# A change to a kernel

A Trainium2 kernel in raw Bass. Each change is traced through the code before it is run; then its result is given, and at the end why.

## The inputs

From the reference program:

~~~python
kernel_name = 'mk_vit_tower_postln_d1_tok_img768_r4_e30c38'
~~~

The reference program's inputs, by name, type and shape:

~~~text
x: float32 [16, 3, 96, 96]
L0_tok_W_emb: float32 [768, 192]
L0_tok_b_emb: float32 [192]
L0_tok_pos_embedding: float32 [1, 37, 192]
L0_tok_cls_token: float32 [1, 1, 192]
L0_attn_Wq: float32 [12, 192, 16]
L0_attn_Wk: float32 [12, 192, 16]
L0_attn_Wv: float32 [12, 192, 16]
L0_attn_bq: float32 [12, 16]
L0_attn_bk: float32 [12, 16]
L0_attn_bv: float32 [12, 16]
L0_attn_Wo: float32 [192, 192]
L0_attn_bo: float32 [192]
L0_ffn_Wr: float32 [192, 8]
L0_ffn_br: float32 [8]
L0_ffn_Wgu: float32 [8, 192, 384]
L0_ffn_bgu: float32 [8, 384]
L0_ffn_Wd: float32 [8, 192, 192]
L0_ffn_bd: float32 [8, 192]
~~~

## The kernel

This version passes the check below. Parts that the changes do not touch are left out, as marked.

~~~python
from contextlib import ExitStack
import concourse.bass as bass
from concourse import mybir
F32 = mybir.dt.float32
F32R = mybir.dt.float32r
BF16 = mybir.dt.bfloat16
U32 = mybir.dt.uint32
ALU = mybir.AluOpType
ACT = mybir.ActivationFunctionType
AX_X = mybir.AxisListType.X
P = 128
IMAGES, SEQ, D = 16, 37, 192
TOKENS = IMAGES * SEQ
HALF = TOKENS // 2
DB = D - P
PATCH_DIM = 768
CHUNKS = PATCH_DIM // P
HEADS, HD = 12, 16
PAIRS, MEMBERS = IMAGES // 2, 2
QG = 3
QH = HEADS // QG
VG = 4
VH = HEADS // VG
VW = 64
PAIR_TOKENS = MEMBERS * SEQ
SCORES = HEADS * SEQ
KEYS = VH * SEQ
EXPERTS, INNER = 8, 192
FT = EXPERTS * INNER // P
TILES = 5
PADDED = TILES * P
LAST = TOKENS - (TILES - 1) * P
PARTS = [(0, 2), (2, 5)]
X_RING = 4
LOTS = 6
TL = FT // LOTS
LOT_GU = TL * P
LOT = 4 * LOT_GU + TL * D
PIECES = 2 * LOTS
PIECE = LOT // 2
STAGES = 4
ATT_SCALE = 0.25
ALPHA, LIMIT, EPS = 1.702, 7.0, 1e-5
MASKED = -1e37
_COLS = [("pos_a", SEQ), ("pos_b", SEQ), ("bemb_a", 1), ("bemb_b", 1), ("cls_a", 1), ("cls_b", 1),
# ... lines 46 to 48 left out
COL = {}
_at = 0
for _name, _n in _COLS:
    COL[_name] = (_at, _at + _n)
    _at += _n
SMALL = _at
def part_range(part):
    a, b = PARTS[part]
    return a * P, min(b * P, TOKENS) - a * P
def build_program(nc, x_t, w_emb, small, w_qk, w_v, w_o, sel, w_experts, out):
    with ExitStack() as ctx:
        def sb(stack, name, shape, dt=F32):
            return stack.enter_context(nc.sbuf_tensor(name, shape, dt))
        def sem(name):
            return ctx.enter_context(nc.semaphore(name))
        sm = sb(ctx, "sm", [P, SMALL])
# ... lines 65 to 95 left out
        zeros_bf = sb(ctx, "zeros_bf", [P, 512], BF16)
        stage = sb(ctx, "stage", [P, STAGES, PIECE])
        with ExitStack() as early:
            x_hi = sb(early, "x_hi", [P, X_RING, TOKENS], F32R)
            x_lo = sb(early, "x_lo", [P, X_RING, TOKENS], F32R)
            x_raw = sb(early, "x_raw", [P, CHUNKS, TOKENS])
            we_raw = sb(early, "we_raw", [P, CHUNKS, D])
            we_sb = sb(early, "we_sb", [P, CHUNKS, 2 * D], F32R)
            sel_raw = sb(early, "sel_raw", [40, FT * P])
            wqk_raw = sb(early, "wqk_raw", [P, 2, 2, D])
            wv_raw = sb(early, "wv_raw", [P, 2, D])
        experts_hi = sb(ctx, "experts_hi", [P, LOTS, LOT], F32R)
        experts_lo = sb(ctx, "experts_lo", [P, LOTS, LOT], F32R)
        ctx_t = sb(ctx, "ctx_t", [P, 2, PADDED])
        with ExitStack() as att:
            keys = sb(att, "keys", [P, QG, PAIRS, QH, SEQ])
            values = sb(att, "values", [KEYS, MEMBERS, PAIRS, VG, VW])
            queries = sb(att, "queries", [P, QG, PAIRS, PAIR_TOKENS])
            rep = [sb(att, f"rep_{n}", [P, IMAGES, VH, SEQ], F32R) for n in ("ahi", "alo", "bst")]
            wv_hi = sb(att, "wv_hi", [P, 2, D], F32R)
            wv_lo = sb(att, "wv_lo", [P, 2, D], F32R)
            with ExitStack() as proj:
                wqk_hi = sb(proj, "wqk_hi", [P, 2, 2, QG, 3 * DB], F32R)
                wqk_lo = sb(proj, "wqk_lo", [P, 2, 2, QG, 3 * DB], F32R)
                h_ahi = sb(proj, "h_ahi", [P, TOKENS], F32R)
                h_alo = sb(proj, "h_alo", [P, TOKENS], F32R)
                h_bst = sb(proj, "h_bst", [P, TOKENS], F32R)
            shifted = sb(att, "shifted", [PAIR_TOKENS, 2, SCORES])
            expd = sb(att, "expd", [PAIR_TOKENS, 2, SCORES])
            probs = sb(att, "probs", [PAIR_TOKENS, 2, SCORES])
            probs_t = sb(att, "probs_t", [KEYS, 2, VG, PAIR_TOKENS])
            top_score = sb(att, "top_score", [PAIR_TOKENS, 2, HEADS])
            prob_sum = sb(att, "prob_sum", [PAIR_TOKENS, 2, HEADS])
            prob_inv = sb(att, "prob_inv", [PAIR_TOKENS, 2, HEADS])
            NMAX = part_range(1)[1]
            GU_RING, RING = 5, 5
            gate = sb(att, "gate", [P, GU_RING, NMAX])
# ... lines 133 to 142 left out
        bank = [ctx.enter_context(nc.psum_tensor(f"bank{i}", [P, 512], F32)) for i in range(8)]
# ... lines 144 to 150 left out
        zeros_done = sem("zeros_done")
        zero_fill = sem("zero_fill")
        pool_zero = sem("pool_zero")
        prep_done = sem("prep_done")
        const_done, const_hi_done, const_lo_done = (
            sem(n) for n in ("const_done", "const_hi_done", "const_lo_done"))
        x_hi_done, x_lo_done = sem("x_hi_done"), sem("x_lo_done")
        we_hi_done, we_lo_done = sem("we_hi_done"), sem("we_lo_done")
        emb_chunk, emb_done = sem("emb_chunk"), sem("emb_done")
        res_b_part, res_done, h_hi_done, h_lo_done = sem("res_b_part"), sem("res_done"), sem("h_hi_done"), sem("h_lo_done")
        wqk_hi_done, wqk_lo_done = sem("wqk_hi_done"), sem("wqk_lo_done")
        qk_ps, q_done, k_done = (sem(n) for n in ("qk_ps", "q_done", "k_done"))
        rep_done, v_ps, v_done = sem("rep_done"), sem("v_ps"), sem("v_done")
        scores_ps, top_done, shift_done, exp_done = (
            sem(n) for n in ("scores_ps", "top_done", "shift_done", "exp_done"))
        sum_done, inv_done, probs_done = sem("sum_done"), sem("inv_done"), sem("probs_done")
        probs_ps, probs_t_done, ctx_ps, ctx_done = (
            sem(n) for n in ("probs_ps", "probs_t_done", "ctx_ps", "ctx_done"))
        y_ps, stats_done, mv_done, std_done, rstd_done, h1_done = (
            sem(n) for n in ("y_ps", "stats_done", "mv_done", "std_done", "rstd_done", "h1_done"))
        h1t_ps, h1_hi_done, h1_lo_done = sem("h1t_ps"), sem("h1_hi_done"), sem("h1_lo_done")
# ... lines 172 to 182 left out
        y2_done, stats2_done, mv2_done, std2_done, rstd2_done, result_done = (
            sem(n) for n in ("y2_done", "stats2_done", "mv2_done", "std2_done", "rstd2_done", "result_done"))
        def col(name, rows=P):
            a, b = COL[name]
            return sm[0:rows, a:b]
        def router_weights():
            return sm[:, COL["wr_a"][0]:COL["wr_b"][1]].rearrange("d (r e) -> d r e", r=2)
        units = [(part, t) for part in range(2) for t in range(FT)]
        UNITS = len(units)
        SPREAD = (2, 2, (8, 16))
        HIDDEN = (4, 4, (8, 13, 18))
        LO = (5, 5, (9, 14, 19))
        DOWN = (6, 6, (10, 15, 20))
        def due(u, step):
            lag, first, sooner = step
            def upto(v):
                return min(UNITS, v + 1 - lag + sum(v >= c for c in sooner)) if v >= first else 0
            return range(upto(u - 1), upto(u))
        GLU_ON_DVE = 2
        LAST_STEP = UNITS + DOWN[0] - len(DOWN[2])
        FIRST_PART_DOWN = next(u for u in range(LAST_STEP) if FT - 1 in due(u, DOWN))
        def tiles_down(u):
            return sum(PARTS[part][1] - PARTS[part][0] for part, _ in units[:u + 1])
        def acc(i):
            rows = LAST if i == TILES - 1 else P
            j = i if i < 2 else 0
            return bank[DOWN_BANK[i]][0:rows, j * D:(j + 1) * D]
        def expert_weights(t, half):
            at = (t % TL) * P
            return [slice((2 * r + half) * LOT_GU + at, (2 * r + half) * LOT_GU + at + P) for r in range(2)]
        def down_weights(t):
            at = 4 * LOT_GU + (t % TL) * D
            return slice(at, at + D)
        QK_BANK = (5, 6, 7, 4, 0, 1)
        SCORES_BANK, VALUES_BANK, PROBS_BANK, CTX_BANK = (6, 7), (4, 2), 5, 3
        Y_BANK = (0, 1, 7, 5, 3)
        H1T_BANK = ((2, 0), (5, 7))
        ROUTER_BANK = (4, 5)
        GATE_BANK, UP_BANK = (0, 2), (1, 6)
        DOWN_BANK = (4, 4, 5, 7, 4)
        def spread_bank(u):
            return 7 if 3 <= u < FT and u % 2 else 3
        WARM_UP = 9
        POSITIONS = 16
        def slots(t, half):
            return t.rearrange("d (m p k) -> d p m k", m=MEMBERS, p=PAIRS)[:, 4 * half:4 * half + 4]
        def qk_bank(g, w):
            return bank[QK_BANK[2 * g + 1 - w]][:, 0:HALF].rearrange("d (p k) -> d p k", p=PAIRS)
        def by_pair(t):
            return t.rearrange("d (p m k) -> d p m k", p=PAIRS // 2, m=MEMBERS)
        block = ctx.enter_context(nc.Block())
        @block.sync
        def _(sp):
            sp.dma_start(we_raw[:, 0, :], w_emb[:, 0, :]).then_inc(we_first_in, 16)
            for c in range(CHUNKS):
                sp.dma_start(x_raw[:, c, :], x_t[:, c, :]).then_inc(x_in[c], 16)
                if c == 0:
                    sp.dma_start(we_raw[:, 1:, :], w_emb[:, 1:, :]).then_inc(we_in, 16)
            sp.dma_start(wqk_raw[:], w_qk).then_inc(wqk_in, 16)
            sp.dma_start(sm[:], small).then_inc(small_in, 16)
            sp.dma_start(wv_raw[:], w_v).then_inc(wv_in, 16)
            sp.dma_start(sel_raw[:], sel).then_inc(sel_in, 16)
            for k in range(PIECES):
                if k >= STAGES:
                    sp.wait_ge(split_done, k - STAGES + 1)
                sp.dma_start(stage[:, k % STAGES, :], w_experts[:, k // 2, k % 2 * PIECE:(k % 2 + 1) * PIECE])\
                    .then_inc(stage_in[k], 16)
                if k == STAGES - 1:
                    sp.dma_start(wo_sb[:], w_o).then_inc(wo_in, 16)
            def store(n, a, b):
                sp.dma_start(out[a * P:b * P, :].rearrange("(i t) d -> t i d", t=P), result[:, a:b, :])\
                    .then_inc(out_done[n], 16)
            sp.wait_ge(result_done, 2)
            store(0, 0, 2)
            sp.wait_ge(last_done, 1)
            sp.dma_start(out[(TILES - 1) * P:TOKENS, :], result[0:LAST, TILES - 1, :]).then_inc(out_done[1], 16)
            sp.wait_ge(result_done, 4)
            store(2, 2, 4)
            for n in range(3):
                sp.wait_ge(out_done[n], 16)
        @block.gpsimd
        def _(pool):
            pool.memset(wqk_hi[:].bitcast(F32), 0.0).then_inc(pool_zero, 1)
            for c in range(CHUNKS):
                pool.wait_ge(we_first_in if c == 0 else we_in, 16)
                pool.tensor_scalar(we_sb[:, c, 0:D], we_raw[:, c, :], 1.0, 1.0, ALU.mult, ALU.mult)\
                    .then_inc(we_hi_done, 1)
                pool.wait_ge(we_hi_done, c + 1)
                pool.tensor_tensor(we_sb[:, c, 2 * P:3 * P], we_raw[:, c, 0:P], we_sb[:, c, 0:P].bitcast(F32),
                                   ALU.subtract).then_inc(we_lo_done, 1)
                pool.tensor_tensor(we_sb[:, c, D:2 * P], we_raw[:, c, P:D], we_sb[:, c, P:D].bitcast(F32),
                                   ALU.subtract).then_inc(we_lo_done, 1)
            pool.wait_ge(wqk_in, 16)
            pool.wait_ge(pool_zero, 1)
            pool.wait_ge(zero_fill, 1)
            for r in range(2):
                for w in range(2):
                    dst = wqk_hi[:, w, r, :, DB:2 * DB]
                    src = wqk_raw[:, w, r, :].rearrange("p (g c) -> p g c", g=QG)
                    pool.tensor_scalar(dst, src, 1.0, 1.0, ALU.mult, ALU.mult).then_inc(wqk_hi_done, 1)
                    pool.wait_ge(wqk_hi_done, 2 * r + w + 1)
                    pool.tensor_tensor(wqk_lo[:, w, r, :, DB:2 * DB], src, dst.bitcast(F32),
                                       ALU.subtract).then_inc(wqk_lo_done, 1)
            pool.memset(queries[:], 0.0).then_inc(pool_zero, 1)
            needs = ((2, 0), (2, 2), (4, 4))
            for dst, src, (hi, lo) in zip(rep, (h_ahi, h_alo, h_bst), needs):
                pool.wait_ge(h_hi_done, hi)
                if lo:
                    pool.wait_ge(h_lo_done, lo)
                view = src[:].bitcast(F32).rearrange("d (s k) -> d s k", s=IMAGES)
                pool.tensor_scalar(dst[:], view.unsqueeze(2).broadcast_to([P, IMAGES, VH, SEQ]), 1.0, 1.0,
                                   ALU.mult, ALU.mult).then_inc(rep_done, 1)
            pool.wait_ge(sel_in, 16)
            pool.tensor_scalar(sel_sb[:], sel_raw[:], 1.0, 1.0, ALU.mult, ALU.mult).then_inc(sel_done, 1)
            pool.memset(ctx_t[:, :, TOKENS:PADDED], 0.0).then_inc(pool_zero, 1)
            pool.wait_ge(emb_done, 4)
            pool.wait_ge(wqk_lo_done, 4)
            pool.wait_ge(wv_lo_done, 1)
            pool.wait_ge(sel_done, 1)
            def split_lo(k):
                lot, cols = k // 2, slice(k % 2 * PIECE, (k % 2 + 1) * PIECE)
                pool.wait_ge(split_hi, k + 1)
                pool.tensor_tensor(experts_lo[:, lot, cols], stage[:, k % STAGES, :],
                                   experts_hi[:, lot, cols].bitcast(F32), ALU.subtract).then_inc(split_done, 1)
            split_lo(0)
            split_lo(1)
            for p in range(PAIRS):
# ... lines 310 to 313 left out
                pool.tensor_tensor(
                    probs[:, p % 2, :].rearrange("q (h k) -> q h k", h=HEADS),
                    expd[:, p % 2, :].rearrange("q (h k) -> q h k", h=HEADS),
                    prob_inv[:, p % 2, :].unsqueeze(2).broadcast_to([PAIR_TOKENS, HEADS, SEQ]),
                    ALU.mult).then_inc(probs_done, 1)
                if p < PAIRS - 2:
                    split_lo(p + 2)
# ... lines 321 to 339 left out
        def _(act):
            def deviations(*tiles):
                for i in tiles:
                    act.wait_ge(mv_done, i + 1)
                    act.activation(std[:, i:i + 1], mv[:, i, 1:2], ACT.Sqrt, bias=eps[:]).then_inc(std_done, 1)
            def h1_rounded(part):
                c0 = PARTS[part][0] * P
                n = (PARTS[part][1] - PARTS[part][0]) * P
                bank_a, bank_b = H1T_BANK[part]
                act.wait_ge(h1t_ps, 2 * part + 1)
                act.activation(h1_ahi[:, c0:c0 + n], bank[bank_a][:, 0:n], ACT.Copy).then_inc(h1_hi_done, 1)
                act.wait_ge(h1t_ps, 2 * part + 2)
                act.activation(h1_bst[0:DB, c0:c0 + n], bank[bank_b][0:DB, 0:n], ACT.Copy)\
                    .then_inc(h1_hi_done, 1)
            def shares(part):
                a, b = PARTS[part]
                act.wait_ge(router, 6 * part + 5)
                for k, sign in ((0, 1.0), (1, -1.0)):
                    act.activation(share[:, k, a:b], gap[:, a:b], ACT.Sigmoid, scale=sign).then_inc(share_done, 1)
            def route_rounded(part):
                a, b = PARTS[part]
                act.wait_ge(route_ps, part + 1)
                act.activation(route_st[0:EXPERTS, a * P:b * P],
                               bank[ROUTER_BANK[part]][0:EXPERTS, 0:(b - a) * P],
                               ACT.Copy).then_inc(route_hi_done, 1)
# ... lines 365 to 378 left out
            for n in range(4):
                half, res, dst = n % 2, (res_a, res_b)[n // 2], (h_ahi[:], h_bst[0:DB, :])[n // 2]
                cols = slice(half * HALF, (half + 1) * HALF)
                act.wait_ge(res_done, n + 1)
                act.activation(slots(dst, half), by_pair(res[:, cols]), ACT.Copy).then_inc(h_hi_done, 1)
            def split_hi_piece(k):
                lot, cols = k // 2, slice(k % 2 * PIECE, (k % 2 + 1) * PIECE)
                act.wait_ge(stage_in[k], 16)
                act.activation(experts_hi[:, lot, cols], stage[:, k % STAGES, :], ACT.Copy).then_inc(split_hi, 1)
            act.wait_ge(emb_done, 4)
            split_hi_piece(0)
            split_hi_piece(1)
            act.wait_ge(pool_zero, 2)
            for g in range(QG):
                act.wait_ge(qk_ps, 2 * g + 2)
                src = qk_bank(g, 0)
                for m in range(MEMBERS):
                    rows = slice(m * DB, (m + 1) * DB)
                    act.activation(queries[rows, g, :, m * SEQ:(m + 1) * SEQ], src[rows], ACT.Identity,
                                   bias=sm[rows, COL["bq"][0] + g:COL["bq"][0] + g + 1]).then_inc(q_done, 1)
            for p in range(PAIRS + 3):
                if p < PAIRS:
                    act.wait_ge(shift_done, p + 1)
                    if p >= 2:
                        act.wait_ge(probs_done, p - 1)
                    act.activation(expd[:, p % 2, :], shifted[:, p % 2, :], ACT.Exp, scale=ATT_SCALE)\
                        .then_inc(exp_done, 1)
                if 2 <= p < PAIRS + 2 and p != PAIRS:
                    q = p - 2
                    act.wait_ge(probs_ps, q + 1)
# ... lines 409 to 413 left out
                if p >= 3 and p != PAIRS:
                    q = p - 3
                    act.wait_ge(ctx_ps, q + 1)
                    for c in range(2):
                        act.activation(ctx_t[:, c, q * PAIR_TOKENS:(q + 1) * PAIR_TOKENS],
                                       bank[CTX_BANK][:, c * PAIR_TOKENS:(c + 1) * PAIR_TOKENS], ACT.Identity,
                                       bias=sm[:, COL["bv"][0] + c:COL["bv"][0] + c + 1]).then_inc(ctx_done, 1)
                if p < PAIRS - 1:
                    split_hi_piece(p + 2)
# ... lines 423 to 435 left out
            def hidden_hi(u):
                n = part_range(units[u][0])[1]
                r = u % RING
                act.wait_ge(hid_done, u + 1)
                if u >= RING:
                    act.wait_ge(down_ps, tiles_down(u - RING))
                act.activation(hid_hi[:, r, 0:n], hid[:, r, 0:n], ACT.Copy).then_inc(hid_hi_done, 1)
            for u in range(LAST_STEP):
# ... lines 444 to 462 left out
                for v in due(u, HIDDEN):
                    if v == UNITS - 2:
                        act.wait_ge(mv2_done, 2)
                        act.activation(std[:, 0:2], mv[:, 0:2, 1], ACT.Sqrt, bias=eps[:]).then_inc(std2_done, 1)
                    hidden_hi(v)
                if u == 3:
# ... lines 469 to 471 left out
            act.wait_ge(mv2_done, TILES)
            act.activation(std[:, 2:TILES], mv[:, 2:TILES, 1], ACT.Sqrt, bias=eps[:]).then_inc(std2_done, 1)
            i = TILES - 1
            act.wait_ge(shift2_done, 1)
            act.activation(result[0:LAST, i, :], acc(i), ACT.Identity, bias=shift2[0:LAST, :],
                           scale=rstd[0:LAST, i:i + 1]).then_inc(last_done, 1)
        @block.vector
        def _(dve):
            dve.memset(zeros_bf[:], 0.0).then_inc(zeros_done, 1)
            dve.memset(eps[:], EPS).then_inc(prep_done, 1)
            dve.memset(route_st[:].bitcast(F32), 0.0).then_inc(prep_done, 1)
            dve.memset(res_a[:, TOKENS:PADDED], 0.0).then_inc(prep_done, 1)
            dve.memset(res_b[:, TOKENS:PADDED], 0.0).then_inc(prep_done, 1)
            for e in range(EXPERTS):
                dve.memset(expert_ids[:, e:e + 1], float(e)).then_inc(prep_done, 1)
            dve.memset(wqk_lo[:].bitcast(F32), 0.0).then_inc(zero_fill, 1)
            dve.memset(values[:, :, :, :, VH * HD:VW], 0.0).then_inc(zero_fill, 1)
            for c in range(CHUNKS):
                dve.wait_ge(x_hi_done, c + 1)
                if c >= X_RING:
                    dve.wait_ge(emb_chunk, c - X_RING + 1)
                dve.tensor_tensor(x_lo[:, c % X_RING, :], x_raw[:, c, :], x_hi[:, c % X_RING, :].bitcast(F32),
                                  ALU.subtract).then_inc(x_lo_done, 1)
            dve.wait_ge(small_in, 16)
            for part, rows in (("a", P), ("b", DB)):
                pos, bias, cls = (col(f"{n}_{part}", rows) for n in ("pos", "bemb", "cls"))
                dve.tensor_scalar(pos[:, 1:SEQ], pos[:, 1:SEQ], bias, None, ALU.add).then_inc(prep_done, 1)
                dve.tensor_scalar(pos[:, 0:1], pos[:, 0:1], cls, None, ALU.add).then_inc(prep_done, 1)
            dve.wait_ge(prep_done, POSITIONS)
            def embedded(n):
                half, res, rows, part = n % 2, (res_a, res_b)[n // 2], (P, DB)[n // 2], "ab"[n // 2]
                dve.wait_ge(emb_done, n + 1)
                dve.tensor_tensor(
                    res[:, half * HALF:(half + 1) * HALF].rearrange("d (b k) -> d b k", k=SEQ),
                    bank[n][0:rows, 0:HALF].rearrange("d (b k) -> d b k", k=SEQ),
                    col(f"pos_{part}", rows).unsqueeze(1).broadcast_to([rows, IMAGES // 2, SEQ]),
                    ALU.add).then_inc(res_done if n < 2 else res_b_part, 1)
                if n >= 2:
                    dve.wait_ge(res_b_part, n - 1)
# ... lines 511 to 513 left out
            def rests(n):
                half, res = n % 2, (res_a, res_b)[n // 2]
                hi, lo = ((h_ahi[:], h_alo[:]), (h_bst[0:DB, :], h_bst[DB:P, :]))[n // 2]
                dve.wait_ge(res_done, n + 1)
                dve.wait_ge(h_hi_done, n + 1)
                dve.tensor_tensor(slots(lo, half), by_pair(res[:, half * HALF:(half + 1) * HALF]),
                                  slots(hi.bitcast(F32), half), ALU.subtract).then_inc(h_lo_done, 1)
            dve.wait_ge(wv_hi_done, 1)
            dve.wait_ge(we_lo_done, 2 * CHUNKS)
            dve.tensor_tensor(wv_lo[:], wv_raw[:], wv_hi[:].bitcast(F32), ALU.subtract)\
                .then_inc(wv_lo_done, 1)
            for n in range(5):
                if n < 4:
                    embedded(n)
                if n >= 1:
                    rests(n - 1)
            for g in range(QG):
                dve.wait_ge(qk_ps, 2 * g + 1)
                bias = sm[:, COL["bk"][0] + g:COL["bk"][0] + g + 1]
                for h in range(QH):
                    keep = sm[:, COL["head_mask"][0] + h:COL["head_mask"][0] + h + 1]
                    dve.tensor_scalar(keys[:, g, :, h, :], qk_bank(g, 1), bias, keep, ALU.add, ALU.mult)\
                        .then_inc(k_done, 1)
            def value_rows(p):
                dve.wait_ge(v_ps, p + 1)
                if p == 0:
                    dve.wait_ge(zero_fill, 2)
                src = bank[VALUES_BANK[p % 2]][0:KEYS, 0:MEMBERS * D].rearrange("k (s c) -> k s c", c=VH * HD)
                keep = col("value_mask", KEYS).unsqueeze(1).broadcast_to([KEYS, MEMBERS * VG, VH * HD])
                dst = values[:, :, p, :, 0:VH * HD]
                dve.tensor_tensor(dst, src.rearrange("k (m g) c -> k m g c", m=MEMBERS),
                                  keep.rearrange("k (m g) c -> k m g c", m=MEMBERS), ALU.mult)\
                    .then_inc(v_done, 1)
            def by_head(t):
                return t.rearrange("q (h k) -> q h k", h=HEADS)
            def pair_step(p):
                if p < PAIRS:
                    src = by_head(bank[SCORES_BANK[p % 2]][0:PAIR_TOKENS, 0:SCORES])
                    dve.wait_ge(scores_ps, p + 1)
                    dve.tensor_reduce(top_score[:, p % 2, :], src, AX_X, ALU.max).then_inc(top_done, 1)
                if p >= 1:
                    q = p - 1
# ... lines 556 to 558 left out
                if p < PAIRS:
# ... lines 560 to 562 left out
                    dve.tensor_tensor(by_head(shifted[:, p % 2, :]), src,
                                      top_score[:, p % 2, :].unsqueeze(2).broadcast_to([PAIR_TOKENS, HEADS, SEQ]),
                                      ALU.subtract).then_inc(shift_done, 1)
                if p >= 1:
                    dve.wait_ge(sum_done, q + 1)
# ... lines 568 to 570 left out
            def norm_stats(i):
                dve.wait_ge(y_ps, i + 1)
                dve.bn_stats(stats[:, i, :], bank[Y_BANK[i]][:, 0:D]).then_inc(stats_done, 1)
                dve.wait_ge(stats_done, i + 1)
                dve.bn_aggr(mv[:, i, :], stats[:, i, :]).then_inc(mv_done, 1)
            def norm_apply(i):
                dve.wait_ge(std_done, i + 1)
                dve.reciprocal(rstd[:, i:i + 1], std[:, i:i + 1]).then_inc(rstd_done, 1)
                dve.wait_ge(rstd_done, i + 1)
                dve.wait_ge(mv_done, i + 1)
                dve.tensor_scalar(h1[:, i, :], bank[Y_BANK[i]][:, 0:D], mv[:, i, 0:1], rstd[:, i:i + 1],
                                  ALU.subtract, ALU.mult).then_inc(h1_done, 1)
            def h1_rests(part):
                c0 = PARTS[part][0] * P
                n = (PARTS[part][1] - PARTS[part][0]) * P
                bank_a, bank_b = H1T_BANK[part]
                dve.wait_ge(h1_hi_done, 2 * part + 1)
                dve.tensor_tensor(h1_alo[:, c0:c0 + n], bank[bank_a][:, 0:n],
                                  h1_ahi[:, c0:c0 + n].bitcast(F32), ALU.subtract).then_inc(h1_lo_done, 1)
                dve.wait_ge(h1_hi_done, 2 * part + 2)
                dve.tensor_tensor(h1_bst[DB:P, c0:c0 + n], bank[bank_b][0:DB, 0:n],
                                  h1_bst[0:DB, c0:c0 + n].bitcast(F32), ALU.subtract).then_inc(h1_lo_done, 1)
            for p in range(PAIRS + 1):
                if p == 0:
# ... lines 595 to 598 left out
                if p == 2:
                    dve.tensor_scalar(bu1[:], col("bu"), 1.0, None, ALU.add).then_inc(const_lo_done, 1)
                if p == 3:
                    dve.wait_ge(const_hi_done, 2)
# ... lines 603 to 673 left out
            def route_rests(part):
                a, b = PARTS[part]
                dve.wait_ge(route_hi_done, part + 1)
                dve.tensor_tensor(route_st[32:40, a * P:b * P], bank[ROUTER_BANK[part]][0:EXPERTS, 0:(b - a) * P],
                                  route_st[0:EXPERTS, a * P:b * P].bitcast(F32), ALU.subtract)\
                    .then_inc(route_lo_done, 1)
            def gates(u):
# ... lines 681 to 694 left out
                dve.tensor_scalar(up[:, r, 0:n], bank[UP_BANK[u % 2]][:, 0:n], bu1[:, t:t + 1], LIMIT + 1.0,
                                  ALU.add, ALU.min).then_inc(up_done, 1)
            def hidden(u):
                n = part_range(units[u][0])[1]
# ... lines 699 to 709 left out
                dve.scalar_tensor_tensor(out=hid[:, r, 0:n], in0=up[:, u % GU_RING, 0:n], scalar=1.0 - LIMIT,
                                         in1=glu[:, r, 0:n], op0=ALU.max, op1=ALU.mult).then_inc(hid_done, 1)
            def hidden_lo(u):
                n = part_range(units[u][0])[1]
                r = u % RING
                dve.wait_ge(hid_hi_done, u + 1)
                if u >= RING:
                    dve.wait_ge(down_ps, tiles_down(u - RING))
                dve.tensor_tensor(hid_lo[:, r, 0:n], hid[:, r, 0:n], hid_hi[:, r, 0:n].bitcast(F32),
                                  ALU.subtract).then_inc(hid_lo_done, 1)
            def sum_h1(i):
                dve.wait_ge(down_ps, tiles_down(FT - 1))
                dve.tensor_tensor(y2[:, i, :], acc(i), h1[:, i, :], ALU.add).then_inc(y2_done, 1)
            def before_norm(i):
                return y2[:, i, :] if i < 2 else acc(i)
            def sum_stats(*tiles):
                for i in tiles:
                    rows = LAST if i == TILES - 1 else P
                    if i < 2:
                        dve.wait_ge(y2_done, i + 1)
                    else:
                        dve.wait_ge(down_ps, tiles_down(UNITS - 1) - (TILES - 1 - i))
                    dve.bn_stats(stats[0:rows, i, :], before_norm(i)).then_inc(stats2_done, 1)
                for n, i in enumerate(tiles):
                    rows = LAST if i == TILES - 1 else P
                    dve.wait_ge(stats2_done, tiles[0] + n + 1)
                    dve.bn_aggr(mv[0:rows, i, :], stats[0:rows, i, :]).then_inc(mv2_done, 1)
            def results(lot, tiles):
                a, b = PARTS[lot]
# ... lines 739 to 746 left out
                for i in tiles:
                    rows = LAST if i == TILES - 1 else P
                    dve.tensor_scalar(result[0:rows, i, :], before_norm(i), mv[0:rows, i, 0:1],
                                      rstd[0:rows, i:i + 1], ALU.subtract, ALU.mult).then_inc(result_done, 1)
            norm_stats(2)
            h1_rests(0)
# ... lines 753 to 792 left out
        def _(pe):
# ... lines 794 to 797 left out
            HI_TERMS = ((0, a_hi), (1, a_hi), (2, b_both), (3, b_both), (0, a_lo), (1, a_lo))
            LO_TERMS = ((0, a_hi), (1, a_hi), (2, b_both), (3, b_both))
            def embed(b, w, x, c, start, stop):
                half = b % 2
                return pe.matmul(bank[b][:, 0:HALF], we_sb[:, c, w],
                                 x[:, c % X_RING, half * HALF:(half + 1) * HALF], start=start, stop=stop)
            for c in range(CHUNKS - 2):
# ... lines 805 to 809 left out
                for b, w in LO_TERMS:
                    mm = embed(b, w, x_lo, c, False, False)
                mm.then_inc(emb_chunk, 1)
            pe.wait_ge(we_lo_done, 2 * CHUNKS)
            pe.wait_ge(x_hi_done, CHUNKS)
            pe.wait_ge(x_lo_done, CHUNKS)
            for out_bank in range(4):
                for c in (CHUNKS - 2, CHUNKS - 1):
                    for terms, x in ((HI_TERMS, x_hi), (LO_TERMS, x_lo)):
                        for b, w in terms:
                            if b == out_bank:
                                mm = embed(b, w, x, c, False, c == CHUNKS - 1 and x is x_lo)
                mm.then_inc(emb_done, 1)
            A_HI, A_LO, B_ALL = ((wqk_hi, 0, h_ahi), (wqk_lo, 0, h_ahi)), ((wqk_hi, 0, h_alo),), \
                ((wqk_hi, 1, h_bst), (wqk_lo, 1, h_bst))
            def query_keys(n, terms):
                g, w = n // 2, 1 - n % 2
                for m in range(MEMBERS):
                    wc = slice(DB - m * DB, DB - m * DB + P)
                    hc = slice(m * HALF, (m + 1) * HALF)
                    for wt, r, h in terms:
                        mm = pe.matmul(bank[QK_BANK[n]][:, 0:HALF], wt[:, w, r, g, wc], h[:, hc],
                                       start=(h is h_ahi and m == 0 and wt is wqk_hi),
                                       stop=(h is h_bst and m == 1 and wt is wqk_lo))
                if h is h_bst:
                    mm.then_inc(qk_ps, 1)
            EARLY = 4
            pe.wait_ge(wqk_lo_done, 2)
            pe.wait_ge(h_hi_done, 2)
            for n in range(EARLY):
                query_keys(n, A_HI)
            pe.wait_ge(h_lo_done, 2)
            for n in range(EARLY):
                query_keys(n, A_LO)
            pe.wait_ge(wqk_lo_done, 4)
            pe.wait_ge(h_hi_done, 4)
            pe.wait_ge(h_lo_done, 4)
            for n in range(2 * QG):
                if n < EARLY:
                    query_keys(n, B_ALL)
                else:
                    query_keys(n, A_HI + A_LO + B_ALL)
            def scores(p):
                ps = bank[SCORES_BANK[p % 2]]
                if p == 0:
                    pe.wait_ge(const_done, 2)
                    pe.wait_ge(q_done, 2 * QG)
                    pe.wait_ge(k_done, QG * QH)
                if p >= 2:
                    pe.wait_ge(shift_done, p - 1)
                pe.matmul(ps[0:PAIR_TOKENS, 0:SCORES].rearrange("q (h k) -> q h k", h=HEADS),
                          ident_bf[0:PAIR_TOKENS, 0:PAIR_TOKENS],
                          causal_bf[0:PAIR_TOKENS, :].unsqueeze(1).broadcast_to([PAIR_TOKENS, HEADS, SEQ]),
                          start=True, stop=False)
                for g in range(QG):
                    mm = pe.matmul(ps[0:PAIR_TOKENS, g * QH * SEQ:(g + 1) * QH * SEQ], queries[:, g, p, :],
                                   keys[:, g, p].rearrange("d h k -> d (h k)"), start=False, stop=(g == QG - 1))
                mm.then_inc(scores_ps, 1)
            def pair_values(p):
                if p == 0:
                    pe.wait_ge(rep_done, 3)
                    pe.wait_ge(wv_lo_done, 1)
                    pe.wait_ge(q_done, 2 * QG - 2)
                if p >= 2:
                    pe.wait_ge(v_done, p - 1)
                for m in range(MEMBERS):
                    terms = ((rep[0], wv_hi, 0), (rep[0], wv_lo, 0), (rep[1], wv_hi, 0),
                             (rep[2], wv_hi, 1), (rep[2], wv_lo, 1))
                    for k, (h, wt, r) in enumerate(terms):
                        mm = pe.matmul(bank[VALUES_BANK[p % 2]][0:KEYS, m * D:(m + 1) * D],
                                       h[:, m * PAIRS + p].rearrange("d v k -> d (v k)"), wt[:, r, :],
                                       start=(k == 0), stop=(k == 4))
                mm.then_inc(v_ps, 1)
            def turn(p):
                pe.wait_ge(probs_done, p + 1)
                if p >= 1:
                    pe.wait_ge(probs_t_done, p)
                for g in range(VG):
                    mm = pe.transpose(bank[PROBS_BANK][0:KEYS, g * PAIR_TOKENS:(g + 1) * PAIR_TOKENS],
                                      probs[:, p % 2, g * KEYS:(g + 1) * KEYS],
                                      sm[0:PAIR_TOKENS, COL["ident"][0]:COL["ident"][0] + PAIR_TOKENS])
                mm.then_inc(probs_ps, 1)
            def contexts(p):
                pe.wait_ge(probs_t_done, p + 1)
                pe.wait_ge(v_done, p + 1)
                if p >= 1:
                    pe.wait_ge(ctx_done, 2 * p)
                for m in range(MEMBERS):
                    for g in range(VG):
                        r0, c0 = VW * (g % 2), (g // 2) * PAIR_TOKENS + m * SEQ
                        mm = pe.matmul(bank[CTX_BANK][r0:r0 + VW, c0:c0 + SEQ], values[:, m, p, g, :],
                                       probs_t[:, p % 2, g, m * SEQ:(m + 1) * SEQ], start=True, stop=True)
                mm.then_inc(ctx_ps, 1)
            ident = col("ident")
            def project(i):
                cols = slice(i * P, (i + 1) * P)
                y = bank[Y_BANK[i]]
                pe.matmul(y[:, 0:D], ctx_t[:, 0, cols], wo_sb[:, 0, :], start=True, stop=False)
                pe.matmul(y[:, 0:D], ctx_t[:, 1, cols], wo_sb[:, 1, :], start=False, stop=False)
                pe.matmul(y[:, 0:P], res_a[:, cols], ident, start=False, stop=False)
                pe.matmul(y[:, P:D], res_b[:, cols], ident[0:DB, 0:DB], start=False, stop=True)\
                    .then_inc(y_ps, 1)
            def turn_h1(part):
                a, b = PARTS[part]
                pe.wait_ge(h1_done, b)
                for r, (c0, c1) in enumerate(((0, P), (P, D))):
                    for i in range(a, b):
                        mm = pe.transpose(bank[H1T_BANK[part][r]][0:c1 - c0, (i - a) * P:(i - a + 1) * P],
                                          h1[:, i, c0:c1], ident)
                    mm.then_inc(h1t_ps, 1)
            def router_logits(part, tiles):
                a, b = PARTS[part]
# ... lines 922 to 932 left out
                if tiles[-1] == b - 1:
                    mm.then_inc(logit_ps, 1)
            def gate_up(u):
                part, t = units[u]
# ... lines 937 to 942 left out
                for which, done, used in ((0, gate_ps, gate_done), (1, up_ps, up_done)):
# ... lines 944 to 949 left out
                    for k, (wt, w, h) in enumerate(terms):
                        mm = pe.matmul(ps, wt[:, lot, w], h[:, t0:t0 + n], start=(k == 0), stop=(k == 4))
                    mm.then_inc(done, 1)
            def routes(part):
                a, b = PARTS[part]
                pe.wait_ge(route_done, 3 * part + 3)
                for i in range(a, b):
                    mm = pe.transpose(bank[ROUTER_BANK[part]][0:EXPERTS, (i - a) * P:(i - a + 1) * P],
                                      route[:, i, :], ident)
                mm.then_inc(route_ps, 1)
            def spreads(u):
                part, t = units[u]
                t0, n = part_range(part)
                if t == 0:
                    pe.wait_ge(route_lo_done, part + 1)
                if u == 3:
                    pe.wait_ge(h1_lo_done, 4)
                before = [v for v in range(u) if spread_bank(v) == spread_bank(u)]
                if before:
                    pe.wait_ge(spread_done, before[-1] + 1)
                pe.matmul(bank[spread_bank(u)][:, 0:n], sel_sb[:, t * P:(t + 1) * P], route_st[:, t0:t0 + n],
                          start=True, stop=True).then_inc(spread_ps, 1)
            def down(u):
# ... lines 973 to 975 left out
                for i in range(a, b):
# ... lines 977 to 984 left out
                    for k, (h, wt) in enumerate(((hid_hi, experts_hi), (hid_lo, experts_hi),
                                                 (hid_hi, experts_lo))):
                        mm = pe.matmul(acc(i), h[:, u % RING, cols], wt[:, t // TL, down_weights(t)],
                                       start=False, stop=(t == FT - 1 and k == 2), skip_group_check=True)
                    mm.then_inc(down_ps, 1)
            pair_values(0)
            for p in range(PAIRS + 3):
# ... lines 992 to 1038 left out
_OUTS = [((TOKENS, D), "float32")]
def kernel(**inputs):
# ... lines 1041 to 1043 left out
    x = np.asarray(inputs["x"])
    f = {k: np.asarray(v) for k, v in inputs.items()}
    side = 6
    px = 16
    patches = x.reshape(IMAGES, 3, side, px, side, px).transpose(0, 2, 4, 1, 3, 5)
    patches = patches.reshape(IMAGES, SEQ - 1, PATCH_DIM)
    patches = np.pad(patches, ((0, 0), (1, 0), (0, 0))).reshape(TOKENS, PATCH_DIM)
    x_t = patches.T.reshape(CHUNKS, P, TOKENS).transpose(1, 0, 2)
    w_emb = f["L0_tok_W_emb"].reshape(CHUNKS, P, D).transpose(1, 0, 2)
    def a_b(w):
        return np.stack([w[:P], np.concatenate([w[P:], w[P:]])], axis=1)
    def flat(w):
        return w.transpose(1, 0, 2).reshape(D, HEADS * HD)
    w_qk = np.stack([a_b(flat(f["L0_attn_Wq"])), a_b(flat(f["L0_attn_Wk"]))], axis=1)
    w_v = a_b(flat(f["L0_attn_Wv"]))
    wo = np.zeros((P, 2, D), np.float32)
    bv = np.zeros((P, 2), np.float32)
    bv_flat = f["L0_attn_bv"].reshape(-1)
    used = VH * HD
    for g in range(VG):
        r0 = VW * (g % 2)
        wo[r0:r0 + used, g // 2] = f["L0_attn_Wo"][g * used:(g + 1) * used]
        bv[r0:r0 + used, g // 2] = bv_flat[g * used:(g + 1) * used]
    wo[used, 0] = f["L0_attn_bo"]
    bv[used, 0] = 1.0
    small = np.zeros((P, SMALL), np.float32)
    def put(name, a):
        c0, c1 = COL[name]
        small[:a.shape[0], c0:c1] = a.reshape(a.shape[0], -1)
    pos = f["L0_tok_pos_embedding"][0, :SEQ].T
    for part, rows in (("a", slice(0, P)), ("b", slice(P, D))):
# ... lines 1075 to 1087 left out
    rows = np.arange(P)
    put("head_mask", (rows[:, None] % DB // HD == np.arange(QH)).astype(np.float32))
    keys = np.arange(KEYS)
    put("value_mask", (keys[:, None] // SEQ == np.arange(VH * HD) // HD).astype(np.float32))
    queries = np.arange(PAIR_TOKENS) % SEQ
# ... lines 1093 to 1106 left out
    def lots(w):
        return w.reshape(P, LOTS, -1)
# ... lines 1109 to 1112 left out
    for name, a in (("x_t", x_t), ("w_emb", w_emb), ("small", small), ("w_qk", w_qk), ("w_v", w_v),
                    ("w_o", wo), ("sel", sel), ("w_experts", w_experts)):
        arrays[name] = np.ascontiguousarray(a)
        args.append(nc.dram_tensor(name, a.shape, mybir.dt.from_np(a.dtype), kind="ExternalInput").ap())
    args.append(nc.dram_tensor("out_0", (TOKENS, D), F32, kind="ExternalOutput").ap())
# ... lines 1118 to 1121 left out
~~~

## The check

Each version is built for the chip and then run in the instruction-level simulator with its race detector on. The run must end, and the outputs must be finite and agree with the reference within bounds. A version can fail by a data race, a semaphore race, a deadlock, NaN or inf, wrong values, a read of memory that it has not written, or a refusal by the build. The simulator fills memory that was never written with NaN and refuses most reads of bytes that still belong to an earlier tile.

## Change 1, to the kernel above

~~~diff
--- before.py
+++ after.py
@@ -102,7 +102,7 @@
             we_raw = sb(early, "we_raw", [P, CHUNKS, D])
             we_sb = sb(early, "we_sb", [P, CHUNKS, 2 * D], F32R)
             sel_raw = sb(early, "sel_raw", [40, FT * P])
-            wqk_raw = sb(early, "wqk_raw", [P, 2, 2, D])
+            wqk_raw = sb(early, "wqk_raw", [P, 2, 2 * D])
             wv_raw = sb(early, "wv_raw", [P, 2, D])
         experts_hi = sb(ctx, "experts_hi", [P, LOTS, LOT], F32R)
         experts_lo = sb(ctx, "experts_lo", [P, LOTS, LOT], F32R)
@@ -115,11 +115,12 @@
             wv_hi = sb(att, "wv_hi", [P, 2, D], F32R)
             wv_lo = sb(att, "wv_lo", [P, 2, D], F32R)
             with ExitStack() as proj:
-                wqk_hi = sb(proj, "wqk_hi", [P, 2, 2, QG, 3 * DB], F32R)
-                wqk_lo = sb(proj, "wqk_lo", [P, 2, 2, QG, 3 * DB], F32R)
+                wqk_hi = sb(proj, "wqk_hi", [P, 2, QG, 2, DB], F32R)
+                wqk_lo = sb(proj, "wqk_lo", [P, 2, QG, 2, DB], F32R)
                 h_ahi = sb(proj, "h_ahi", [P, TOKENS], F32R)
                 h_alo = sb(proj, "h_alo", [P, TOKENS], F32R)
                 h_bst = sb(proj, "h_bst", [P, TOKENS], F32R)
+                all_keys = sb(proj, "all_keys", [P, 2, PAIRS, SEQ])
             shifted = sb(att, "shifted", [PAIR_TOKENS, 2, SCORES])
             expd = sb(att, "expd", [PAIR_TOKENS, 2, SCORES])
             probs = sb(att, "probs", [PAIR_TOKENS, 2, SCORES])
@@ -159,7 +160,8 @@
         emb_chunk, emb_done = sem("emb_chunk"), sem("emb_done")
         res_b_part, res_done, h_hi_done, h_lo_done = sem("res_b_part"), sem("res_done"), sem("h_hi_done"), sem("h_lo_done")
         wqk_hi_done, wqk_lo_done = sem("wqk_hi_done"), sem("wqk_lo_done")
-        qk_ps, q_done, k_done = (sem(n) for n in ("qk_ps", "q_done", "k_done"))
+        qk_ps, q_done, k_done, all_keys_done, own_keys_done = (
+            sem(n) for n in ("qk_ps", "q_done", "k_done", "all_keys_done", "own_keys_done"))
         rep_done, v_ps, v_done = sem("rep_done"), sem("v_ps"), sem("v_done")
         scores_ps, top_done, shift_done, exp_done = (
             sem(n) for n in ("scores_ps", "top_done", "shift_done", "exp_done"))
@@ -226,8 +228,8 @@
         POSITIONS = 16
         def slots(t, half):
             return t.rearrange("d (m p k) -> d p m k", m=MEMBERS, p=PAIRS)[:, 4 * half:4 * half + 4]
-        def qk_bank(g, w):
-            return bank[QK_BANK[2 * g + 1 - w]][:, 0:HALF].rearrange("d (p k) -> d p k", p=PAIRS)
+        def qk_bank(g, m, w):
+            return bank[QK_BANK[2 * g + m]][w * DB:(w + 1) * DB, 0:HALF].rearrange("d (p k) -> d p k", p=PAIRS)
         def by_pair(t):
             return t.rearrange("d (p m k) -> d p m k", p=PAIRS // 2, m=MEMBERS)
         block = ctx.enter_context(nc.Block())
@@ -262,7 +264,7 @@
                 sp.wait_ge(out_done[n], 16)
         @block.gpsimd
         def _(pool):
-            pool.memset(wqk_hi[:].bitcast(F32), 0.0).then_inc(pool_zero, 1)
+            pool.memset(queries[:], 0.0).then_inc(pool_zero, 1)
             for c in range(CHUNKS):
                 pool.wait_ge(we_first_in if c == 0 else we_in, 16)
                 pool.tensor_scalar(we_sb[:, c, 0:D], we_raw[:, c, :], 1.0, 1.0, ALU.mult, ALU.mult)\
@@ -273,17 +275,12 @@
                 pool.tensor_tensor(we_sb[:, c, D:2 * P], we_raw[:, c, P:D], we_sb[:, c, P:D].bitcast(F32),
                                    ALU.subtract).then_inc(we_lo_done, 1)
             pool.wait_ge(wqk_in, 16)
-            pool.wait_ge(pool_zero, 1)
-            pool.wait_ge(zero_fill, 1)
             for r in range(2):
-                for w in range(2):
-                    dst = wqk_hi[:, w, r, :, DB:2 * DB]
-                    src = wqk_raw[:, w, r, :].rearrange("p (g c) -> p g c", g=QG)
-                    pool.tensor_scalar(dst, src, 1.0, 1.0, ALU.mult, ALU.mult).then_inc(wqk_hi_done, 1)
-                    pool.wait_ge(wqk_hi_done, 2 * r + w + 1)
-                    pool.tensor_tensor(wqk_lo[:, w, r, :, DB:2 * DB], src, dst.bitcast(F32),
-                                       ALU.subtract).then_inc(wqk_lo_done, 1)
-            pool.memset(queries[:], 0.0).then_inc(pool_zero, 1)
+                src = wqk_raw[:, r, :].rearrange("p (g w c) -> p g w c", g=QG, w=2)
+                pool.tensor_scalar(wqk_hi[:, r], src, 1.0, 1.0, ALU.mult, ALU.mult).then_inc(wqk_hi_done, 1)
+                pool.wait_ge(wqk_hi_done, r + 1)
+                pool.tensor_tensor(wqk_lo[:, r], src, wqk_hi[:, r].bitcast(F32),
+                                   ALU.subtract).then_inc(wqk_lo_done, 1)
             needs = ((2, 0), (2, 2), (4, 4))
             for dst, src, (hi, lo) in zip(rep, (h_ahi, h_alo, h_bst), needs):
                 pool.wait_ge(h_hi_done, hi)
@@ -296,7 +293,7 @@
             pool.tensor_scalar(sel_sb[:], sel_raw[:], 1.0, 1.0, ALU.mult, ALU.mult).then_inc(sel_done, 1)
             pool.memset(ctx_t[:, :, TOKENS:PADDED], 0.0).then_inc(pool_zero, 1)
             pool.wait_ge(emb_done, 4)
-            pool.wait_ge(wqk_lo_done, 4)
+            pool.wait_ge(wqk_lo_done, 2)
             pool.wait_ge(wv_lo_done, 1)
             pool.wait_ge(sel_done, 1)
             def split_lo(k):
@@ -388,13 +385,18 @@
             act.wait_ge(emb_done, 4)
             split_hi_piece(0)
             split_hi_piece(1)
-            act.wait_ge(pool_zero, 2)
+            act.wait_ge(pool_zero, 1)
             for g in range(QG):
-                act.wait_ge(qk_ps, 2 * g + 2)
-                src = qk_bank(g, 0)
                 for m in range(MEMBERS):
+                    act.wait_ge(qk_ps, 2 * g + m + 1)
                     rows = slice(m * DB, (m + 1) * DB)
-                    act.activation(queries[rows, g, :, m * SEQ:(m + 1) * SEQ], src[rows], ACT.Identity,
+                    if m == 0:
+                        if g >= 2:
+                            act.wait_ge(k_done, QH * (g - 1))
+                        act.activation(all_keys[rows, g % 2], qk_bank(g, m, 1), ACT.Identity,
+                                       bias=sm[rows, COL["bk"][0] + g:COL["bk"][0] + g + 1])\
+                            .then_inc(all_keys_done, 1)
+                    act.activation(queries[rows, g, :, m * SEQ:(m + 1) * SEQ], qk_bank(g, m, 0), ACT.Identity,
                                    bias=sm[rows, COL["bq"][0] + g:COL["bq"][0] + g + 1]).then_inc(q_done, 1)
             for p in range(PAIRS + 3):
                 if p < PAIRS:
@@ -484,7 +486,6 @@
             dve.memset(res_b[:, TOKENS:PADDED], 0.0).then_inc(prep_done, 1)
             for e in range(EXPERTS):
                 dve.memset(expert_ids[:, e:e + 1], float(e)).then_inc(prep_done, 1)
-            dve.memset(wqk_lo[:].bitcast(F32), 0.0).then_inc(zero_fill, 1)
             dve.memset(values[:, :, :, :, VH * HD:VW], 0.0).then_inc(zero_fill, 1)
             for c in range(CHUNKS):
                 dve.wait_ge(x_hi_done, c + 1)
@@ -528,16 +529,21 @@
                 if n >= 1:
                     rests(n - 1)
             for g in range(QG):
-                dve.wait_ge(qk_ps, 2 * g + 1)
-                bias = sm[:, COL["bk"][0] + g:COL["bk"][0] + g + 1]
+                dve.wait_ge(qk_ps, 2 * g + 2)
+                rows = slice(DB, P)
+                dve.tensor_scalar(all_keys[rows, g % 2], qk_bank(g, 1, 1),
+                                  sm[rows, COL["bk"][0] + g:COL["bk"][0] + g + 1], None, ALU.add)\
+                    .then_inc(own_keys_done, 1)
+                dve.wait_ge(all_keys_done, g + 1)
+                dve.wait_ge(own_keys_done, g + 1)
                 for h in range(QH):
                     keep = sm[:, COL["head_mask"][0] + h:COL["head_mask"][0] + h + 1]
-                    dve.tensor_scalar(keys[:, g, :, h, :], qk_bank(g, 1), bias, keep, ALU.add, ALU.mult)\
+                    dve.tensor_scalar(keys[:, g, :, h, :], all_keys[:, g % 2], keep, None, ALU.mult)\
                         .then_inc(k_done, 1)
             def value_rows(p):
                 dve.wait_ge(v_ps, p + 1)
                 if p == 0:
-                    dve.wait_ge(zero_fill, 2)
+                    dve.wait_ge(zero_fill, 1)
                 src = bank[VALUES_BANK[p % 2]][0:KEYS, 0:MEMBERS * D].rearrange("k (s c) -> k s c", c=VH * HD)
                 keep = col("value_mask", KEYS).unsqueeze(1).broadcast_to([KEYS, MEMBERS * VG, VH * HD])
                 dst = values[:, :, p, :, 0:VH * HD]
@@ -823,32 +829,29 @@
             A_HI, A_LO, B_ALL = ((wqk_hi, 0, h_ahi), (wqk_lo, 0, h_ahi)), ((wqk_hi, 0, h_alo),), \
                 ((wqk_hi, 1, h_bst), (wqk_lo, 1, h_bst))
             def query_keys(n, terms):
-                g, w = n // 2, 1 - n % 2
-                for m in range(MEMBERS):
-                    wc = slice(DB - m * DB, DB - m * DB + P)
-                    hc = slice(m * HALF, (m + 1) * HALF)
-                    for wt, r, h in terms:
-                        mm = pe.matmul(bank[QK_BANK[n]][:, 0:HALF], wt[:, w, r, g, wc], h[:, hc],
-                                       start=(h is h_ahi and m == 0 and wt is wqk_hi),
-                                       stop=(h is h_bst and m == 1 and wt is wqk_lo))
+                g, m = n // 2, n % 2
+                hc = slice(m * HALF, (m + 1) * HALF)
+                for wt, r, h in terms:
+                    mm = pe.matmul(bank[QK_BANK[n]][:, 0:HALF], wt[:, r, g].rearrange("d w c -> d (w c)"), h[:, hc],
+                                   start=(h is h_ahi and wt is wqk_hi),
+                                   stop=(h is h_bst and wt is wqk_lo))
                 if h is h_bst:
                     mm.then_inc(qk_ps, 1)
             EARLY = 4
-            pe.wait_ge(wqk_lo_done, 2)
+            pe.wait_ge(wqk_lo_done, 1)
             pe.wait_ge(h_hi_done, 2)
             for n in range(EARLY):
                 query_keys(n, A_HI)
             pe.wait_ge(h_lo_done, 2)
             for n in range(EARLY):
                 query_keys(n, A_LO)
-            pe.wait_ge(wqk_lo_done, 4)
+            for n in range(EARLY, 2 * QG):
+                query_keys(n, A_HI + A_LO)
+            pe.wait_ge(wqk_lo_done, 2)
             pe.wait_ge(h_hi_done, 4)
             pe.wait_ge(h_lo_done, 4)
             for n in range(2 * QG):
-                if n < EARLY:
-                    query_keys(n, B_ALL)
-                else:
-                    query_keys(n, A_HI + A_LO + B_ALL)
+                query_keys(n, B_ALL)
             def scores(p):
                 ps = bank[SCORES_BANK[p % 2]]
                 if p == 0:
@@ -1054,7 +1057,8 @@
         return np.stack([w[:P], np.concatenate([w[P:], w[P:]])], axis=1)
     def flat(w):
         return w.transpose(1, 0, 2).reshape(D, HEADS * HD)
-    w_qk = np.stack([a_b(flat(f["L0_attn_Wq"])), a_b(flat(f["L0_attn_Wk"]))], axis=1)
+    by_group = [flat(f[n]).reshape(D, QG, 1, DB) for n in ("L0_attn_Wq", "L0_attn_Wk")]
+    w_qk = a_b(np.concatenate(by_group, axis=2).reshape(D, 2 * D))
     w_v = a_b(flat(f["L0_attn_Wv"]))
     wo = np.zeros((P, 2, D), np.float32)
     bv = np.zeros((P, 2), np.float32)
~~~

### Trace

1. The diff, hunk by hunk.
 - `wqk_raw` becomes [128, 2, 384].
 - `wqk_hi`/`wqk_lo` become [128, 2, 3, 2, 64]; `all_keys` [128, 2, 8, 37] is added in `proj`.
 - Semaphores `all_keys_done` and `own_keys_done` are added.
 - `qk_bank(g, m, w)` now returns 64 rows of bank `QK_BANK[2g+m]`.
 - Pool: the `wqk_hi` memset goes, the `queries` memset moves first, two waits go, and the split loop runs over r only.
 - Pool's later wait becomes `wqk_lo_done` 2.
 - ACT: waits `pool_zero` 1, waits per bank, and copies member 0's keys.
 - DVE: the `wqk_lo` memset goes; the key loop copies member 1's keys, then masks from `all_keys`; `value_rows` waits `zero_fill` 1.
 - PE: `query_keys` is per (group, member), with new wait counts and order.
 - Host: `w_qk` is packed by group, query then key.

2. Are the packed weights right? `by_group` gives (192, 3, 1, 64) twice; concatenation on axis 2 gives (192, 3, 2, 64), flattened to 384. `a_b` makes [128, 2, 384], which matches `wqk_raw`. Pool's view `"p (g w c) -> p g w c"` has w=0 for queries and w=1 for keys. `wt[:, r, g].rearrange("d w c -> d (w c)")` is 128 contiguous columns, so output rows 0-63 are queries and 64-127 are keys, as `qk_bank` slices them. The packing agrees.

3. Were the removed zero fills needed? The old tensors had 192 columns per group with only the middle 64 written. The new ones are written whole by `wqk_hi[:, r]` and `wqk_lo[:, r]`, so there is no unwritten byte. Each iteration increments each semaphore once: hi 1, 2 and lo 1, 2. PE's `wqk_lo_done` 1 covers r=0 for the A terms (lo follows the hi of the same r, with a wait), and 2 covers r=1 for `B_ALL`. Closed.

4. `zero_fill` now has one increment, from the `values` memset, and `value_rows` waits 1. Closed. `pool_zero` now totals 2: the `queries` memset, then the `ctx_t` memset. ACT's wait for 1 covers the first, since the second is issued much later, behind waits on data. A left-out line might wait on a higher `pool_zero` count; the printed lines do not settle that.

5. Matmul groups. n = 0..5 go to banks 5, 6, 7, 4, 0, 1. Each starts with `h is h_ahi and wt is wqk_hi`, the first term, and stops at `B_ALL`'s last. The Trainium skill says a starting matmul clears accumulate bits over its bank and quadrants; six distinct banks keep the groups apart. Banks 0 and 1 are now written before `h_hi_done` 4. Could DVE still be reading embeddings from them? `embedded(0)` and `embedded(1)` raise `res_done` 1 and 2 on completing those reads, ACT waits for these before `h_hi_done` 2, and PE has waited `h_hi_done` 2. Ordered.

6. Key values. `slots` lays tokens out as (m p k), so `hc` for m selects one member: 296 columns, 8 pairs of 37. ACT, m=0: bank rows 64-127 go to `all_keys` rows 0-63, with bias rows 0-63. DVE: rows 64-127 of the m=1 bank go to rows 64-127. Then four masks per g produce `keys`. The former `(x + bias) * keep` is kept in two instructions. The shifted ACT operand reads one PSUM input and an SBUF bias at another start partition; each is a whole 64-row span, and `h1_rests` likewise writes partitions other than those it reads.

7. Slots of `all_keys`. g=0 uses slot 0, g=1 slot 1, g=2 slot 0 again. ACT waits `k_done` 4 before g=2's write, which covers g=0's four mask reads. DVE's own write for g=2 to rows 64-127 follows those reads on DVE; ACT's `k_done` wait does not concern it, and DVE's own wait for `own_keys_done` 2 at g=1 covers the reads, since that increment is on a DVE instruction issued after them. DVE waits both `all_keys_done` g+1 and `own_keys_done` g+1 before masking. No cycle: `k_done` 4 needs only g=0's copies, which precede g=2 on ACT. The increments of `all_keys_done` all come from ACT, in order.

8. PSUM shared by two readers. For m=1, ACT reads rows 0-63 of bank (g, 1) and DVE rows 64-127 of the same bank. The Trainium skill's PSUM page says that different quadrants of one bank may be accessed at once; these are quadrants 0-1 against 2-3. No conflict there.

9. Who overwrites each QK bank next, and does that wait cover both readers? Under the old layout each bank held one w: bank 4 (n=3) held g=1 queries, read only by ACT. Now bank 4 is g=1, m=1, with two readers: ACT's query copy (q_done 4) and DVE's `all_keys[rows, g % 2], qk_bank(g, 1, 1)` at g=1 (own_keys_done 2).
 The next writer is `pair_values(0)`, with `VALUES_BANK[0]` = 4. Its waits are `rep_done` 3, `wv_lo_done` 1 and `q_done` 2*3-2 = 4. `q_done` 4 comes from ACT after g=1, m=1: ACT has passed `qk_ps` 4 and done its own copies, with no `k_done` wait yet (that one occurs at g=2). So it says nothing about DVE.

10. Do the other waits imply DVE's g=1 read? `rep_done` 3 needs `h_hi_done` 4 and `h_lo_done` 4, the last from `rests(3)`, which DVE issues before the key loop. `wv_lo_done` is earlier still. The printed PE stream between `query_keys` and `pair_values(0)` holds only definitions and `ident`. DVE must do g=0's copy, wait for ACT, and run four masks before its g=1 read, so nothing forces that read ahead of PE.
 The bytes overlap: PE writes `bank[4][0:KEYS, m*D:(m+1)*D]`, rows 0-110 and columns 0-383; DVE reads rows 64-127, columns 0-295. The common rows are 64-110, all columns 0-295. This is an unordered write against a read in PSUM.

11. The remaining reuse. `scores(0)` takes bank 6 (g=0, m=1), and `scores(1)` bank 7 (g=1, m=0). The waits `q_done` 6 and `k_done` 12 cover ACT and DVE for every group. Bank 5 is taken by `turn`, downstream of scores. `shifted`, `expd` and `probs` reuse `proj` bytes, also after `scores_ps`, hence after `k_done` 12. These close.

12. Weighing. The layout arithmetic and the new handshakes hold. The uncovered one is `pair_values(0)`, whose `q_done` 4 was enough when ACT alone read bank 4 and is not now that DVE reads its upper half. The missing order exists on every schedule, so a race detector should report it near the start of attention, before any later left-out `pool_zero` wait could matter. The forecast is a data race on bank 4.

Verdict before the run: it fails with a data race (chance of passing: 7 in 100).

### Result

The version failed with a data race.

~~~text
PsumBankConflict: PSUM bank conflict (core 0): PE WRITE(bank4) and the earlier DVE READ(bank4) both use PSUM bank 4, partitions 64-95, and nothing orders them: the earlier instruction is DVE instruction #41 and engine PE is only synchronized with DVE instructions through #35.
Prior Instruction I-799 : DVE TensorScalarPtr wait:S[qk_ps]>=4 out=[dt.float32@all_keys_set+38184:[[592, 64], [1, 296]]] in=[dt.float32@bank4_set+32768:[[512, 64], [1, 296]], dt.float32@sm_set+34834:[[543, 64], [1, 1]]] op0=AluOpType.add reverse0=False op1=AluOpType.bypass reverse1=False apply_transpose=False is_tensor_scalar_addr=False is_scalar_tensor_tensor=False is_tensor_tensor_scan=False negate_second_output=False  update:S[own_keys_done]++1
Current Instruction I-1500 :  PE Matmult wait:S[q_done]>=4 out=[dt.float32@bank4_set:[[512, 111], [1, 192]]] in=[dt.float32r@wv_hi_set:[[384, 128], [1, 192]], dt.float32r@rep_ahi_set:[[1776, 128], [1, 111]]] start_tensor_calc=True stop_tensor_calc=False tile_size=(128, 128) tile_position=(0, 0) 
~~~

## Trying a fix

Steps 9 and 10 found this. I-799 is `own_keys_done` increment 2, from `qk_bank(1, 1, 1)`; I-1500 opens `pair_values(0)` on bank 4 behind `q_done` 4, and partitions 64-95 are shared. PE needs the g=1 reader's own completion, `own_keys_done` 2; waiting for masks is unnecessary.

~~~diff
--- before.py
+++ after.py
@@ -874,4 +874,5 @@
                     pe.wait_ge(wv_lo_done, 1)
                     pe.wait_ge(q_done, 2 * QG - 2)
+                    pe.wait_ge(own_keys_done, 2)
                 if p >= 2:
                     pe.wait_ge(v_done, p - 1)
~~~

The new wait puts DVE's g=1 read before PE's first write to bank 4, while `q_done` 4 still covers ACT. It cannot close a cycle: DVE reaches that read using `qk_ps` 4 and `all_keys_done` 1, both earlier than any value product. The third increment comes from DVE after the counted two. Banks 6 and 7 already wait for `k_done` 12. The remaining risk is a left-out wait counting three `pool_zero` increments, now only two. Chance of passing: 86 in 100.

The patched version passed the check.

The run confirms that the added wait orders DVE's g=1 read before the first value product that PE writes to bank 4. The try called that PE's first write to bank 4, which it is not: `query_keys(3)` wrote the bank earlier, and DVE reads what it left there. It was not run on a chip. The patch cures the fault and keeps the new layout. `pair_values(0)` gives up starting before that read; since the four masks of g=0 precede it on DVE, they are waited for too. The forecast's risk of a `pool_zero` count in left-out lines was a guess, and the run showed no such fault.

## Why change 1 failed

The deciding rule is on the Trainium skill's PSUM page: two engines that access one bank and quadrant need an order between them. A count raised by one reader gives no order for the other unless that reader had waited for the other, directly or through a chain of waits, and ACT's only wait for DVE in its key loop, `k_done` 4, comes at g=2, after `q_done` 4.

In the passing kernel bank 4 held group 1's queries for both members. Only ACT read it, so `q_done` 4 covered every reader.

On a chip (not run), overlap would raise `PSUM_COLLISION`, and an earlier PE write would destroy keys not yet read; whether it strikes depends on timing.

The trace in hindsight. The forecast was right. Steps 9 and 10 decided it, and both hold: step 9 found that `q_done` 4 "says nothing about DVE", and step 10 checked that `rep_done` and `wv_lo_done` do not imply the g=1 copy either.

Step 4 left open whether an unseen line waits for a higher `pool_zero` count. The patched version passes with the same increments, which settles that for the check. The same pass supports the conclusions of steps 5, 7 and 11 in the simulator only.

To carry over. When a change re-packs what a PSUM bank holds so that a second engine reads it, check that the bank's next writer is ordered after each reader of the same quadrants, by a semaphore from that reader or through a chain of waits; a count that covered the only reader before may say nothing about the new one.
